# A change to a kernel

A Trainium2 kernel in raw Bass. Each change is traced through the code before it is run; then its result is given, and at the end why.

## The inputs

From the reference program:

~~~python
kernel_name = 'mk_perceiver_d2_seqx_r4_3369b1'
~~~

The reference program's inputs, by name, type and shape:

~~~text
x: float32 [2, 256, 256]
ctx_768: float32 [2, 4096, 192]
L0_xattn_Wq: float32 [256, 1024]
L0_xattn_Wk: float32 [192, 1024]
L0_xattn_Wv: float32 [192, 1024]
L0_xattn_Wo: float32 [1024, 256]
L0_xattn_bo: float32 [256]
L0_xattn_q_down: float32 [256, 32]
L0_xattn_q_up: float32 [32, 1024]
L0_xattn_q_alpha: float32 [1]
L0_xattn_k_down: float32 [192, 32]
L0_xattn_k_up: float32 [32, 1024]
L0_xattn_k_alpha: float32 [1]
L0_xattn_v_down: float32 [192, 32]
L0_xattn_v_up: float32 [32, 1024]
L0_xattn_v_alpha: float32 [1]
L0_xattn_o_down: float32 [1024, 32]
L0_xattn_o_up: float32 [32, 256]
L0_xattn_o_alpha: float32 [1]
L0_xattn_Wk_ipa: float32 [192, 1024]
L0_xattn_Wv_ipa: float32 [192, 1024]
L0_attn_W_in: float32 [1288, 256]
L0_attn_b_in: float32 [1288]
L0_attn_conv_w: float32 [768, 4]
L0_attn_conv_b: float32 [768]
L0_attn_dt_bias: float32 [8]
L0_attn_A_log: float32 [8]
L0_attn_D: float32 [8]
L0_attn_norm_w: float32 [512]
L0_attn_W_out: float32 [256, 512]
L0_attn_b_out: float32 [256]
L0_ffn_gate_w: float32 [8, 256]
L0_ffn_w_gate: float32 [8, 128, 256]
L0_ffn_w_up: float32 [8, 128, 256]
L0_ffn_w_down: float32 [8, 256, 128]
L1_xattn_Wq: float32 [256, 256]
L1_xattn_bq: float32 [256]
L1_xattn_Wk: float32 [192, 256]
L1_xattn_bk: float32 [256]
L1_xattn_Wv: float32 [192, 256]
L1_xattn_bv: float32 [256]
L1_xattn_Wo: float32 [256, 256]
L1_xattn_bo: float32 [256]
L1_xattn_ln_gamma: float32 [256]
L1_xattn_ln_beta: float32 [256]
L1_attn_w_q: float32 [256, 256]
L1_attn_w_k: float32 [256, 256]
L1_attn_w_v: float32 [256, 256]
L1_attn_w_o: float32 [256, 256]
L1_ffn_gate_w: float32 [8, 256]
L1_ffn_beta: float32 [8]
L1_ffn_gate_proj_w: float32 [8, 256, 512]
L1_ffn_up_proj_w: float32 [8, 256, 512]
L1_ffn_down_proj_w: float32 [8, 512, 256]
L1_ffn_shared_gate_w: float32 [1, 256, 512]
L1_ffn_shared_up_w: float32 [1, 256, 512]
L1_ffn_shared_down_w: float32 [1, 512, 256]
~~~

## The kernel

This version passes the check below. Parts that the changes do not touch are left out, as marked.

~~~python
from contextlib import ExitStack
import numpy as np
import concourse.bass as bass
from concourse import mybir
from concourse.alu_op_type import AluOpType as ALU
F32 = mybir.dt.float32
F32R = mybir.dt.float32r
U32 = mybir.dt.uint32
ACT = mybir.ActivationFunctionType
AX = mybir.AxisListType.X
P = 128
B = 2
L = 256
# ... lines 14 to 17 left out
CD = 192
CB = CD - P
N = 4096
KT = N // P
LN_EPS = 1e-5
BANK = 512
class Core:
# ... lines 25 to 30 left out
        self.psum = ctx.enter_context(nc.psum_tensor("psum_banks", [P, 8, BANK], F32))
# ... lines 32 to 34 left out
    def sem(self, ctx, name, lasting=False):
        semaphore = (self.program if lasting else ctx).enter_context(self.nc.semaphore(self.unused(name)))
        if not lasting:
            assert semaphore.num not in self.counted, "a semaphore that hasn't been cleared since its last use"
            self.counted.add(semaphore.num)
        return semaphore
    def clear_semaphores(self):
# ... lines 42 to 44 left out
        with self.nc.Block() as block:
            @block.gpsimd
            def _(pool):
                for first, last in zip(firsts, lasts):
                    pool.sem_clear(range(first, last + 1))
# ... lines 50 to 77 left out
def layernorm_transposed(core, xnT, tag, meanwhile=None, rows=None):
    nc, psum = core.nc, core.psum
# ... lines 80 to 129 left out
PAIRS = H0 // 2
# ... lines 131 to 134 left out
CHUNK = 512
CHUNKS = N // CHUNK
STEPS = KT // 2
# ... lines 138 to 169 left out
def l0_weights(core, w_parts, s, wk, wv, parts_stored):
    nc, psum = core.nc, core.psum
    wq, raw, up, down, alpha = s.wq, s.raw, s.up, s.down, s.alpha
    with ExitStack() as ctx:
# ... lines 174 to 178 left out
        product = core.sem(ctx, "down_up_product")
# ... lines 180 to 183 left out
        with nc.Block() as block:
# ... lines 185 to 190 left out
            def _(pe):
# ... lines 192 to 196 left out
                for j in range(12):
# ... lines 198 to 200 left out
                    pe.matmul(psum[:, 2 + j % 4, :], downT[:, i, :], up[n][:, half * 512:(half + 1) * 512],
                              start=True, stop=True).then_inc(product, 1)
            @block.vector
            def _(dve):
# ... lines 205 to 211 left out
                for j in range(12):
# ... lines 213 to 216 left out
                    dve.wait_ge(product, j + 1)
# ... lines 218 to 235 left out
    nc, psum = core.nc, core.psum
# ... lines 237 to 260 left out
class FirstWeights:
    def __init__(self, core, ctx, w_parts):
        self.w_parts = w_parts
        self.wk_p = core.sbuf(ctx, "wk_pair", [P, 2, SPLITS, P], F32R)
# ... lines 265 to 267 left out
    def load_keys(self, sp, m):
        sp.dma_start(self.wk_p[:, m % 2, :, :].bitcast(F32),
                     self.w_parts[0, :, :, m % PAIRS * P:(m % PAIRS + 1) * P]).then_inc(self.wk_in[m % 2], 16)
    def load_values(self, sp, quad):
        at = quad % QUADS * QW0
        sp.dma_start(self.wv_q[:, :, :].bitcast(F32), self.w_parts[1, :, :, at:at + QW0]).then_inc(self.wv_in, 16)
def own_half(chunk, parity):
    rows = slice(CB, P) if parity == 0 else slice(0, CB)
# ... lines 276 to 281 stand in the diff
    s.wA = core.sbuf(ctx, "w_ipaA", [P, ID0])
    s.wB = core.sbuf(ctx, "w_ipaB", [CB, ID0])
    s.pairs = [(s.tok[b * IPA:(b + 1) * IPA, :], a["ctx_768"][b, N - IPA:N, :]) for b in range(B)]
    s.pairs += [(s.wA[:, :], a["L0_xattn_Wk_ipa"][0:P, :]), (s.wB[:, :], a["L0_xattn_Wk_ipa"][P:CD, :])]
    s.arrived = core.sem(ctx, "ipa_in")
    return s
def l0_last_weights_and_context(core, last, qT, p_ipaT, parts_stored, first_w, tokens, started, cA_hi, cA_lo, cB):
    nc, psum = core.nc, core.psum
    HK = H0 * IPA
    G, SLOTS, STEPS_C = tokens.G, tokens.SLOTS, tokens.STEPS
    tok, wA, wB = last.tok, last.wA, last.wB
    with ExitStack() as ctx:
# ... lines 294 to 299 left out
        top = core.sbuf(ctx, "s_ipa_max", [P, TT * H0])
# ... lines 301 to 305 left out
        k_done = core.sem(ctx, "k_ipa_done")
# ... lines 307 to 313 left out
        turned = core.sem(ctx, "ctx_turned")
        hi_ready = core.sem(ctx, "ctx_hi")
        lo_ready = core.sem(ctx, "ctx_lo")
        def columns_of(i):
            return slice(i * G * P, (i + 1) * G * P)
        with nc.Block() as block:
            @block.sync
            def _(sp):
# ... lines 322 to 325 left out
                for i in range(started, STEPS_C):
                    if i >= SLOTS:
                        sp.wait_ge(turned, i - SLOTS + 1)
# ... lines 329 to 333 left out
            def _(pe):
                def turn(i):
# ... lines 336 to 339 left out
                    turn_tokens(pe, core, 2 * (i % 2), tokens.tok[:, i % SLOTS, :, :]).then_inc(turned, 1)
# ... lines 341 to 351 left out
                done.then_inc(k_done, 1)
# ... lines 353 to 373 left out
            def _(dve):
                def low(i):
# ... lines 376 to 378 left out
                    for parity in range(2):
                        part = low_half(cB, i, parity)
# ... lines 381 to 389 left out
                dve.wait_ge(k_done, 1)
# ... lines 391 to 407 left out
                dve.tensor_reduce(top[:, :], sp, AX, ALU.max).then_inc(soft, 1)
# ... lines 409 to 425 left out
            def _(act):
                for i in range(STEPS_C):
                    act.wait_ge(turned, i + 1)
                    act.activation(cA_hi[:, columns_of(i)], psum[:, 2 * (i % 2), :], ACT.Copy).then_inc(hi_ready, 1)
                    act.activation(cB[:, columns_of(i)], psum[:, 2 * (i % 2) + 1, :], ACT.Copy).then_inc(hi_ready, 1)
# ... lines 431 to 467 left out
class ContextLoads:
    G = 4
    SLOTS = 4
    STEPS = KT // G
    def __init__(self, core, ctx, b):
        self.core, self.b = core, b
# ... lines 474 to 476 left out
        rows = slice(step * self.G * P, (step + 1) * self.G * P)
        slot = step % self.SLOTS
        load_tokens(sp, self.core, self.tok[:, slot, :, :], self.b, rows, self.arrived[slot])
UNITS = B * PAIRS
TWOS = STEPS // 2
FIRST = -1
END = UNITS * TWOS
def keys_at(m, c):
    return (m - 1) * TWOS + c - 2
def first_maxima_at(c, i):
    return max(c - 2, (2 * c + i - 2) // 3 if c > 0 else FIRST)
def spread_at(m):
    return m * TWOS - 2
def high_queries_at(m):
    return (m - 2) * TWOS + 1
def low_queries_at(m):
    return (m - 1) * TWOS + (3 if m % 2 == 0 else -1)
def values_at(quad, c):
    return (2 * quad - 1) * TWOS + c
def values_pieces_up_to(g):
    return sum(values_at(quad, c) <= g for quad in range(1, UNITS // 2) for c in range(TWOS))
# ... lines 498 to 505 stand in the diff
            if (m, c) == (1, 1):
                behind[FIRST].append(("keys", m, c))
# ... lines 508 to 520 stand in the diff
        out += [("keys", 0, c + 1)] * (c + 1 < CHUNKS)
        out += [("max", 0, c, 0), ("max", 0, c, 1)]
        out += [("values", 0, c - 1)] * (c > 0)
    return out
def l0_attention(core, keep, late, first_w, cA_hi, cA_lo, cB, qT, p_ipaT):
    nc, psum = core.nc, core.psum
    QW = 4 * HD0
    PASSES = ((0, cA_hi), (1, cA_hi), (0, cA_lo), (2, cB), (3, cB))
    SUMS = STEPS
# ... lines 530 to 542 stand in the diff
        wk_p, wv_q, wk_in, wv_in = first_w.wk_p, first_w.wv_q, first_w.wk_in, first_w.wv_in
        keys = core.sbuf(ctx, "keys", [P, 2, 2, N], F32R)
        values = core.sbuf(ctx, "values", [P, KT, QW])
        q_hi = core.sbuf(ctx, "q_hi", [P, Q_SLOTS, L], F32R)
        q_lo = core.sbuf(ctx, "q_lo", [P, 2, L], F32R)
        part_max = core.sbuf(ctx, "part_max", [P, 2, 2, CHUNKS])
# ... lines 549 to 551 left out
        last_bias = core.sbuf(ctx, "last_bias", [P, 1])
        probs = core.sbuf(ctx, "probs", [P, SLOTS, 2, 2, L])
        sums = core.sbuf(ctx, "sums", [P, 2, 2, L])
        raw = core.sbuf(ctx, "raw_out", [P, 2, L])
        sem = lambda n: core.sem(ctx, n)
        tok_in = [sem(f"ctx_tok_in{i}") for i in range(4)]
        parts_kept = [sem(f"ctx_parts_kept_b{b}") for b in range(B)]
        q_hi_ready, q_lo_ready = sem("q_hi_ready"), sem("q_lo_ready")
        k_done, v_done = sem("k_done"), sem("v_done")
        k_hi = sem("k_hi")
        k_lo = sem("k_lo")
        v_kept = sem("v_kept")
        widened = sem("ctx_widened")
        turned = sem("ctx_turned")
        ctx_hi, ctx_lo = sem("ctx_hi"), sem("ctx_lo")
        m_done = sem("max_scores_done")
        m_read = sem("max_scores_read")
        max_ready = sem("neg_max_ready")
# ... lines 570 to 591 left out
        def rows(h):
            return slice(HD0 * h, HD0 * (h + 1))
        def columns_of(c):
            return slice(c * CHUNK, (c + 1) * CHUNK)
# ... lines 596 to 603 left out
        with nc.Block() as block:
            @block.sync
            def _(sp):
# ... lines 607 to 616 left out
                def keep_parts(b):
                    for i, part in enumerate((cA_hi, cA_lo, cB)):
                        sp.dma_start(core.context_parts[b, i, :, :], part[:, :].bitcast(F32)).then_inc(parts_kept[b], 16)
                widen_second()
                keep_parts(0)
                for m in range(2, UNITS):
                    sp.wait_ge(k_done, (m - 1) * CHUNKS)
# ... lines 624 to 631 left out
                    if m == PAIRS:
                        sp.wait_ge(parts_kept[0], 48)
                        sp.wait_ge(widened, 32)
                        for c in range(CHUNKS):
                            sp.wait_ge(k_done, (PAIRS - 1) * CHUNKS + c + 1)
                            load_tokens_of_second(c)
                sp.wait_ge(k_done, UNITS * CHUNKS)
                sp.wait_ge(v_done, UNITS // 2 * STEPS)
# ... lines 640 to 648 left out
            def _(pool):
# ... lines 650 to 653 left out
                for n in range(UNITS):
                    if n >= 1:
                        pool.wait_ge(den_done, n)
                    for step in range(1, STEPS - (n == UNITS - 1)):
                        pool.wait_ge(p_ready, n * STEPS + step + 1)
# ... lines 659 to 662 left out
                    if n < UNITS - 1:
                        pool.wait_ge(summed, n * SUMS + STEPS - 1)
                        pool.tensor_tensor(sums[:, :, 0, :], sums[:, :, 0, :], sums[:, :, 1, :], ALU.add).then_inc(summed, 1)
            @block.scalar
            def _(act):
                def prepare(piece, alone=False):
                    kind, bank = piece[0], bank_of(piece, alone)
                    if kind == "keys":
                        _, m, c = piece
                        act.wait_ge(k_done, m * CHUNKS + c + 1)
                        act.activation(keys[:, m % 2, 0, columns_of(c)], psum[:, bank, :], ACT.Copy).then_inc(k_hi, 1)
                    if kind == "values":
                        _, quad, c = piece
                        kept = values[:, 4 * c:4 * c + 4, :].rearrange("p (t two) n -> p two t n", two=2)
                        for parity in range(2):
                            act.wait_ge(v_done, quad * STEPS + 2 * c + parity + 1)
                            act.activation(kept[:, parity, :, :], psum[:, bank + parity, :].rearrange("p (t n) -> p t n", t=2),
                                           ACT.Copy).then_inc(v_kept, 1)
                    if kind in ("turn_a", "turn_b"):
                        c, second = piece[2], kind == "turn_b"
                        act.wait_ge(turned, 2 * c + second + 1)
                        act.activation((cB if second else cA_hi)[:, columns_of(c)], psum[:, bank, :],
                                       ACT.Copy).then_inc(ctx_hi, 1)
                def weights(n, step):
                    bank = 4 + 2 * (step % 2)
                    act.wait_ge(s_done, n * STEPS + step + 1)
                    if n * STEPS + step >= SLOTS:
                        act.wait_ge(pv_done, n * STEPS + step - SLOTS + 1)
                        act.wait_ge(summed, n * SUMS + (max(step - SLOTS, 1) if step >= SLOTS else step - SLOTS))
                    scores = psum[:, bank:bank + 2, :].rearrange("p h (k q) -> p h k q", q=L)
                    if step < STEPS - 1:
                        act.activation(probs[:, step % SLOTS, :, :, :], scores, ACT.Exp, scale=SCALE0).then_inc(p_ready, 1)
# ... lines 695 to 698 left out
                def high_queries(m):
                    q = qT[:, m % PAIRS, m // PAIRS * L:(m // PAIRS + 1) * L]
                    act.activation(q_hi[:, m % Q_SLOTS, :], q, ACT.Copy).then_inc(q_hi_ready, 1)
                def shift_banks(step):
                    m, bank = step // STEPS, 4 + 2 * (step % 2)
# ... lines 704 to 742 left out
            def _(dve):
                def queries_of(n):
                    return qT[:, n % PAIRS, n // PAIRS * L:(n // PAIRS + 1) * L]
                def low_queries(m):
                    if m >= 2:
                        dve.wait_ge(s_done, (m - 1) * STEPS)
# ... lines 749 to 751 left out
                def prepare(piece, alone=False):
                    kind, bank = piece[0], bank_of(piece, alone)
                    if kind == "keys":
                        _, m, c = piece
                        dve.wait_ge(k_hi, m * CHUNKS + c + 1)
                        dve.tensor_tensor(keys[:, m % 2, 1, columns_of(c)], psum[:, bank, :],
                                          keys[:, m % 2, 0, columns_of(c)].bitcast(F32), ALU.subtract).then_inc(k_lo, 1)
                    if kind == "max":
                        _, m, c, i = piece
                        width = CHUNK if c < CHUNKS - 1 else CHUNK - IPA
                        if c == 0 and m >= 1:
                            dve.wait_ge(max_ready, m)
                        dve.wait_ge(m_done, (m * CHUNKS + c) * 2 + i + 1)
                        dve.tensor_reduce(part_max[:, :, i, c], psum[:, bank:bank + 2, 0:width], AX, ALU.max).then_inc(m_read, 1)
                    if kind == "turn_a":
                        c = piece[2]
                        dve.wait_ge(ctx_hi, 2 * c + 1)
                        dve.tensor_tensor(cA_lo[:, columns_of(c)], psum[:, bank, :], cA_hi[:, columns_of(c)].bitcast(F32),
                                          ALU.subtract).then_inc(ctx_lo, 1)
                    if kind == "turn_b":
                        c = piece[2]
                        dve.wait_ge(ctx_hi, 2 * c + 2)
                        for parity in range(2):
                            part = low_half(cB, c, parity)
                            last = dve.tensor_tensor(part, own_half(psum[:, bank, :], parity), part.bitcast(F32), ALU.subtract)
                        last.then_inc(ctx_lo, 1)
                def maxima(m):
                    dve.wait_ge(m_read, (m + 1) * CHUNKS * 2)
# ... lines 780 to 802 left out
                def keep_output_part(step):
# ... lines 804 to 817 left out
                    if step == 6:
                        dve.wait_ge(o_turned, 7)
                        dve.tensor_copy(o.tokA[:, :], psum[:, 0, 0:B * IPA])
                        dve.tensor_copy(o.tokB[:, :], psum[0:CB, 0, B * IPA:2 * B * IPA]).then_inc(o_kept, 1)
# ... lines 822 to 825 left out
                    if step == 8:
                        dve.wait_ge(vT_zeroed, 1)
                        dve.wait_ge(o_turned, 9)
                        own = o.vT[:, :].rearrange("p (j x) -> p j x", j=PAIRS)
# ... lines 830 to 842 left out
                dve.tensor_copy(ident_r[:, :], core.ident[:, :]).then_inc(out_kept, 1)
                low_queries(0)
                for piece in first_pieces():
                    prepare(piece, alone=True)
                maxima(0)
# ... lines 848 to 854 stand in the diff
                    for m in range(1, UNITS):
                        if g == spread_at(m):
                            shifts(m)
                    if g >= TWOS:
                        if 1 <= g % TWOS <= QUARTERS:
                            invert(g // TWOS - 1, g % TWOS - 1)
                        if QUARTERS < g % TWOS <= QUARTERS + 2:
                            scale_raw(g // TWOS - 1, g % TWOS - QUARTERS - 1)
                    for piece in top[g][1:]:
                        prepare(piece)
                    for m in range(1, UNITS):
                        if g == keys_at(m, CHUNKS - 1):
# ... lines 867 to 874 left out
                    if g % TWOS == TWOS - 1 and g > 0:
                        keep_raw(g // TWOS)
# ... lines 877 to 880 left out
            def _(pe):
                def wait_for_bank(piece):
                    kind, m, *at = previous[piece]
                    if kind == "keys":
                        pe.wait_ge(k_lo, m * CHUNKS + at[0] + 1)
                    elif kind == "max":
                        pe.wait_ge(m_read, (m * CHUNKS + at[0]) * 2 + at[1] + 1)
                    elif kind == "spread":
# ... lines 889 to 895 stand in the diff
                    if kind == "keys":
                        _, m, c = piece
                        if alone and c >= 2:
                            pe.wait_ge(k_lo, c - 1)
                        if c == 0:
# ... lines 901 to 909 stand in the diff
                        if not alone:
                            pe.wait_ge(p_ready, 2 * values_at(quad, c) + 4)
                        elif c >= 1:
                            pe.wait_ge(v_kept, 2 * c)
                        if c == 0:
                            pe.wait_ge(wv_in, (quad + 1) * 16)
                        tile = lambda j, parity: slice((4 * c + 2 * j + parity) * P, (4 * c + 2 * j + parity + 1) * P)
                        for j in range(2):
                            for parity in range(2):
                                pe.matmul(psum[:, bank + parity, j * QW:(j + 1) * QW], cB[rows(parity), tile(j, parity)],
                                          wv_q[rows(parity), 3, :], start=j == 0, stop=False)
                        for parity in range(2):
# ... lines 922 to 926 left out
                    if kind == "max":
# ... lines 928 to 930 left out
                        if not alone:
                            pe.wait_ge(m_read, (m * CHUNKS + c) * 2 + i)
                        elif c >= 1:
                            pe.wait_ge(m_read, 2 * (c - 1) + i + 1)
                        pe.wait_ge(k_hi, m * CHUNKS + c + 1)
# ... lines 936 to 938 left out
                        last.then_inc(m_done, 1)
                    if kind in ("turn_a", "turn_b"):
                        c, part = piece[2], cA_lo if kind == "turn_a" else cB
                        pe.wait_ge(tok_in[c % 4], (c // 4 + 1) * 32)
                        for g in range(CHUNK // P):
                            tile = slice(c * CHUNK + g * P, c * CHUNK + (g + 1) * P)
                            last = pe.transpose(psum[:, bank, g * P:(g + 1) * P], part[:, tile].bitcast(F32), core.ident[:, :])
                        last.then_inc(turned, 1)
                def spread_maxima(m):
                    wait_for_bank(("spread", m))
                    pe.wait_ge(max_ready, m + 1)
                    for i in range(2):
                        for h in range(2):
                            at = 2 * h + i
                            last = pe.matmul(psum[:, 0, at * P:(at + 1) * P], neg_max[:, at:at + 1].to_broadcast([P, P]),
                                             ident_r[:, :], start=True, stop=True)
                    last.then_inc(spread, 1)
                def scores(m, step):
                    bank = 4 + 2 * (step % 2)
                    pe.wait_ge(shifted, m * STEPS + step + 1)
                    pe.wait_ge(k_lo, m * CHUNKS + step // 2 + 1)
                    if step == 0:
                        pe.wait_ge(q_lo_ready, m + 1)
                    products = ((0, q_hi[:, m % Q_SLOTS, :]), (0, q_lo[:, m % 2, :]), (1, q_hi[:, m % Q_SLOTS, :]))
                    for k, (part, queries) in enumerate(products):
                        for j in range(2):
                            kt = 2 * step + j
                            for h in range(2):
                                last = pe.matmul(psum[:, bank + h, j * L:(j + 1) * L],
                                                 keys[rows(h), m % 2, part, kt * P:(kt + 1) * P], queries[rows(h), :],
                                                 start=False, stop=False, skip_group_check=True)
                    last.then_inc(s_done, 1)
                def weigh(n, step):
                    pe.wait_ge(p_ready, n * STEPS + step + 1)
                    if n % 2 == 0:
                        pe.wait_ge(v_kept, n // 2 * STEPS + step // 2 * 2 + 2)
                    if step == 0 and n >= 1:
                        pe.wait_ge(raw_kept, n)
                    for j in range(2):
                        kt = 2 * step + j
                        for h in range(2):
                            at = n % 2 * P + HD0 * h
                            last = pe.matmul(psum[rows(h), 3, 0:L], values[:, kt, at:at + HD0],
                                             probs[:, step % SLOTS, h, j, :], start=kt == 0, stop=kt == KT - 1,
# ... lines 983 to 1003 left out
                def output_part(step):
# ... lines 1005 to 1023 left out
                    if step == 7:
                        pe.wait_ge(m_read, UNITS * CHUNKS * 2)
# ... lines 1026 to 1041 left out
                    if step in (10, 11, 12, 13):
# ... lines 1043 to 1050 left out
                        if tt < TT // 2:
                            output_rows(tt, range(PAIRS), False, tt % 2 == 1).then_inc(y_done, 1)
                        else:
                            output_rows(tt, range(PAIRS - 1), False, False)
                for piece in first_pieces():
                    prepare(piece, alone=True)
                spread_maxima(0)
                prepare(("values", 0, CHUNKS - 1), alone=True)
                prepare(("keys", 1, 0))
                pe.wait_ge(m_read, CHUNKS * 2)
                pe.wait_ge(k_lo, CHUNKS)
# ... lines 1062 to 1068 stand in the diff
                        scores(step // STEPS, step % STEPS)
                    for piece in top[g][:1]:
                        prepare(piece)
                    for m in range(1, UNITS):
                        if g == spread_at(m):
                            spread_maxima(m)
                    if g >= 0:
                        for step in (2 * g, 2 * g + 1):
                            weigh(step // STEPS, step % STEPS)
                            if step == 2 * g and len(top[g]) > 2:
                                prepare(top[g][1])
                        if g % TWOS == TWOS - 1:
                            denominators(g // TWOS)
                    for piece in top[g][2 if g >= 0 and len(top[g]) > 2 else 1:]:
                        prepare(piece)
                    for piece in behind[g]:
# ... lines 1085 to 1087 left out
                for tt in range(TT // 2, TT):
                    pe.wait_ge(out_kept, 2 * UNITS + tt - TT // 2)
                    output_rows(tt, (PAIRS - 1,), False, tt % 2 == 1).then_inc(y_done, 1)
    return w_state_space
def l0_cross_attention(core, keep):
# ... lines 1093 to 1095 left out
    with ExitStack() as attention, ExitStack() as late:
# ... lines 1097 to 1099 left out
        cB = core.sbuf(late, "cB", [P, N], F32R, side="right")
# ... lines 1101 to 1123 left out
def turned_weights(core, items, tag, loads):
    nc, psum = core.nc, core.psum
    with ExitStack() as ctx:
        turned = core.sem(ctx, tag + "_w_turned")
        kept = [core.sem(ctx, f"{tag}_w_kept{i}") for i in range(2)]
        with nc.Block() as block:
            @block.tensor
            def _(pe):
                for semaphore, count in loads:
                    pe.wait_ge(semaphore, count)
                for i, (src, dst) in enumerate(items):
# ... lines 1135 to 1137 left out
                    pe.transpose(psum[0:cols, i % 8, 0:rows], src, core.ident[0:rows, 0:rows]).then_inc(turned, 1)
            @block.scalar
            def _(act):
                for i, (src, dst) in enumerate(items):
                    if i % 2 == 0:
                        rows, cols = src.shape
                        act.wait_ge(turned, i + 1)
                        act.activation(dst, psum[0:cols, i % 8, 0:rows], ACT.Copy).then_inc(kept[0], 1)
            @block.vector
            def _(dve):
                for i, (src, dst) in enumerate(items):
                    if i % 2 == 1:
                        rows, cols = src.shape
                        dve.wait_ge(turned, i + 1)
# ... lines 1152 to 1177 left out
    nc, psum = core.nc, core.psum
# ... lines 1179 to 1262 left out
def ssm_scan(core, s):
    nc, psum = core.nc, core.psum
    UNITS = B * SH
# ... lines 1266 to 1381 left out
    nc, psum = core.nc, core.psum
# ... lines 1383 to 1510 left out
def route(core, xnT, w, beta, top, weight, tag, sort=None):
    nc, psum = core.nc, core.psum
    with ExitStack() as ctx:
# ... lines 1514 to 1525 left out
        turned = core.sem(ctx, tag + "_gate_turned")
# ... lines 1527 to 1534 left out
        with nc.Block() as block:
# ... lines 1536 to 1542 left out
            def _(pe):
# ... lines 1544 to 1547 left out
                last.then_inc(turned, 1)
# ... lines 1549 to 1559 left out
            def _(dve):
                dve.wait_ge(turned, 1)
# ... lines 1562 to 1583 left out
                dve.tensor_copy(index_f[:, :, :], index[:, :, 0:top]).then_inc(index_ready, 1)
# ... lines 1585 to 1596 left out
                if top == 2:
                    dve.wait_ge(picked, top * TT)
# ... lines 1599 to 1624 left out
def split_turned_weights(core, rows, tag, loads):
    nc, psum = core.nc, core.psum
    with ExitStack() as ctx:
        turned = core.sem(ctx, tag + "_w_turned")
# ... lines 1629 to 1631 left out
        with nc.Block() as block:
            @block.tensor
            def _(pe):
                for semaphore, count in loads:
                    pe.wait_ge(semaphore, count)
                for i, (sources, hi, lo) in enumerate(rows):
# ... lines 1638 to 1641 left out
                    last.then_inc(turned, 1)
            @block.scalar
            def _(act):
                for i, (sources, hi, lo) in enumerate(rows):
                    act.wait_ge(turned, i + 1)
# ... lines 1647 to 1653 left out
def l0_mixture(core, s, w_l1):
    nc, psum, a = core.nc, core.psum, core.args
    with ExitStack() as ctx:
# ... lines 1657 to 1660 left out
        rows = []
# ... lines 1662 to 1671 left out
        with ExitStack() as late:
# ... lines 1673 to 1685 left out
            turned, chosen_ready = sem("route0_turned"), sem("experts_ident_ready")
# ... lines 1687 to 1692 left out
            with nc.Block() as block:
# ... lines 1694 to 1698 left out
                def _(pe):
# ... lines 1700 to 1725 left out
                    last.then_inc(turned, 1)
# ... lines 1727 to 1744 left out
                def _(act):
# ... lines 1746 to 1751 left out
                    act.wait_ge(turned, 1)
# ... lines 1753 to 1799 left out
MT = M1 // P
# ... lines 1801 to 1832 left out
    s.before = core.sbuf(ctx, "tokens_before", [P, P])
    s.thresholds = core.sbuf(ctx, "tile_thresholds", [P, TT])
    s.tile_number = core.sbuf(ctx, "tile_number", [P, ROUTED])
    s.sums = core.sbuf(ctx, "choice_sums", [P, 4, PAD + CHOICES, EX])
# ... lines 1837 to 1857 left out
def l1_mixture(core, s):
    nc, psum, a = core.nc, core.psum, core.args
    with ExitStack() as ctx:
# ... lines 1861 to 1882 left out
        sem = lambda n: core.sem(ctx, "moe1_" + n)
# ... lines 1884 to 1896 left out
        routed, _ = routed_weights(core)
# ... lines 1898 to 1913 left out
        with nc.Block() as block:
            @block.sync
            def _(sp):
# ... lines 1917 to 1924 left out
                def load_x(first, last, arrived):
                    sp.dma_start(x_slot[:, first:last, :],
                                 s.x_slots[first * P:last * P, :].rearrange("(i p) d -> p i d", p=P)).then_inc(arrived, 16)
# ... lines 1928 to 1943 left out
            def _(pe):
# ... lines 1945 to 1952 left out
                def product(n, bank, which):
                    hi, lo = x_parts(n)
                    slot = lot(n) % 2
                    passes = [(x, w, c) for x, w in ((hi, w_hi), (hi, w_lo), (lo, w_hi)) for c in range(DC)]
                    for k, (x, w, c) in enumerate(passes):
                        if k == 4 and which == 0:
                            if n < SHARED:
                                pe.wait_ge(x_lo_ready, DC)
                            else:
                                pe.wait_ge(xT_lo_ready, n - SHARED + 1)
                        last = pe.matmul(psum[:, bank, :], x[:, c, :], w[:, slot, which, c, :],
                                         start=k == 0, stop=k == len(passes) - 1)
                    return last
                def gate_up(n):
# ... lines 1967 to 1970 left out
                    for which, done in ((0, gate_done), (1, up_done)):
# ... lines 1972 to 1974 left out
                        product(n, 2 * which + n % 2, which).then_inc(done, 1)
# ... lines 1976 to 1990 left out
                def down(n):
# ... lines 1992 to 1997 left out
                    passes = [(h, w, m) for h, w in ((hT_hi, wd_hi), (hT_hi, wd_lo), (hT_lo, wd_hi)) for m in range(MT)]
# ... lines 1999 to 2012 left out
            def _(act):
                def split(lot, part):
# ... lines 2015 to 2017 left out
                    if lot >= 2:
                        act.wait_ge((gate_done, up_done, down_done)[part], last_of(lot - 2) + 1)
                    if part < 2:
                        act.activation(w_hi[:, slot, part, :, :], w_gu[:, raw, part, :, :], ACT.Copy).then_inc(w_hi_ready, 1)
# ... lines 2022 to 2185 left out
GROUPS = H1 // GROUP
# ... lines 2187 to 2191 left out
def l1x_queries(core, s, first):
    nc, psum = core.nc, core.psum
    with ExitStack() as ctx:
# ... lines 2195 to 2201 left out
        q_hi = core.sbuf(ctx, "q1_normed_hi", [P, TT, H1, HD1], F32R)
# ... lines 2203 to 2211 left out
        turned = core.sem(ctx, "q1_turned")
# ... lines 2213 to 2304 left out
def l1x_keys_values(core, b, s, keys, values, inv_norm, k_ready):
    nc, psum = core.nc, core.psum
    G = 4
    SLOTS = C_SLOTS
    cA_hi, cA_lo, cB = (s.c.parts[:, i, :, :] for i in range(3))
    arrived = s.c.arrived[b]
    with ExitStack() as ctx:
        sq = core.sbuf(ctx, "k1_squared", [P, 2, CHUNK])
        norm = core.sbuf(ctx, "k1_norm", [P, KT])
        sem = lambda n: core.sem(ctx, n)
        k_done = sem("k1_done")
        k_hi = sem("k1_hi")
# ... lines 2317 to 2325 left out
        with nc.Block() as block:
# ... lines 2327 to 2348 left out
            def _(pe):
                passes = ((0, cA_hi), (1, cA_hi), (0, cA_lo), (2, cB), (3, cB))
# ... lines 2351 to 2444 left out
        for i, row in enumerate((hi, lo, hi)):
# ... lines 2446 to 2448 left out
def l1x_attention(core, b, s, keys, inv_norm, k_ready):
    nc, psum = core.nc, core.psum
    HALVES = 2 * GROUPS
    STEPS1 = GROUPS * KT
    with ExitStack() as ctx:
        PROB_SLOTS = 3
        probs = core.sbuf(ctx, "probs1", [P, PROB_SLOTS, GROUP, L])
        sem = lambda n: core.sem(ctx, n)
# ... lines 2457 to 2460 left out
        with nc.Block() as block:
# ... lines 2462 to 2476 left out
            def _(act):
                for step in range(STEPS1):
                    kt = step % KT
# ... lines 2480 to 2482 left out
                    bank = 2 + 2 * (step % 3)
# ... lines 2484 to 2486 left out
            def _(pe):
                def scores(step):
                    g, kt = step // KT, step % KT
                    half, at = kt // HT, kt % HT * P
                    if kt % HT == 0:
                        pe.wait_ge(k_ready[half], (g + 1) * PAIR_COPIES * 16)
                    if step >= 3:
                        pe.wait_ge(p_ready, step - 2)
                    for pair in range(2):
                        for h in range(2):
                            rows = slice(GD * h, GD * (h + 1))
                            last = pe.matmul(psum[:, 2 + 2 * (step % 3) + h, pair * L:(pair + 1) * L],
                                             s.k_pairs[rows, half, pair, at:at + P],
                                             s.q_parts[rows, 2 * g + pair, b * L:(b + 1) * L], start=True, stop=True)
                    last.then_inc(s_done, 1)
                def weigh(step):
                    g, kt = step // KT, step % KT
# ... lines 2504 to 2518 left out
def l1x_output(core, s, w_self, w_mixture):
    nc, psum = core.nc, core.psum
    with ExitStack() as ctx:
# ... lines 2522 to 2530 left out
        sem = lambda n: core.sem(ctx, n)
        turned, o_step, o_ready, o_turned, oT_ready = (sem(n) for n in ("o1_turned", "o1_inv_ready", "o1_ready", "o1_back", "o1T_ready"))
# ... lines 2533 to 2606 left out
def l1_cross_attention(core, ctx, first):
# ... lines 2608 to 2629 left out
    with ExitStack() as big:
        keys = core.sbuf(big, "keys1", [P, GROUPS, N], F32R)
# ... lines 2632 to 2654 left out
def l1_self_attention(core, s):
    nc, psum = core.nc, core.psum
    with ExitStack() as ctx:
# ... lines 2658 to 2672 left out
        with ExitStack() as mid:
# ... lines 2674 to 2680 left out
            turned, kept = sem("qk_self_turned"), [sem("qk_self_kept_act"), sem("qk_self_kept_dve")]
# ... lines 2682 to 2684 left out
            def turned_to(r, i):
                side, first = rounds[r]
# ... lines 2687 to 2791 left out
        sem = lambda n: core.sem(ctx, n)
# ... lines 2793 to 2800 left out
        with nc.Block() as block:
# ... lines 2802 to 2810 left out
            def _(pe):
                def scores(i):
                    item, bank = items[i], bank_of(i)
                    if i >= SLOTS:
                        other = items[i - SLOTS]
                        pe.wait_ge(ready[other[0]], count[other])
                    if item[0] == "turn":
                        b = item[1]
                        pe.wait_ge(max_ready, (b + 1) * len(tops[0]))
                        for t in range(QT):
                            last = pe.transpose(psum[0:H1, bank, t * P:(t + 1) * P],
                                                neg_max[:, b * QT + t, :, :].rearrange("p j h -> p (j h)"), core.ident[:, :])
                    else:
                        kind, b, x, y = item
                        g, at = (y, x) if kind == "top" else (x, y)
                        if kind == "exp":
                            pe.wait_ge(neg_in[b], 16 * HEAD_PAIRS)
                        tile, whole = slice(b * L + at * P, b * L + (at + 1) * P), slice(b * L, (b + 1) * L)
                        still, moving = (0, 1) if kind == "top" else (1, 0)
                        for pair in range(2):
                            for h in range(2):
                                rows = slice(GD * h, GD * (h + 1))
                                last = pe.matmul(psum[:, bank + h, pair * L:(pair + 1) * L], turned_parts[rows, still, 2 * g + pair, tile],
                                                 turned_parts[rows, moving, 2 * g + pair, whole], start=True, stop=True)
                    last.then_inc(s_done, 1)
# ... lines 2836 to 2871 left out
            def _(act):
                for i, item in enumerate(items):
                    bank = bank_of(i)
# ... lines 2875 to 2886 left out
            def _(dve):
# ... lines 2888 to 2892 left out
                for i, item in enumerate(items):
                    bank = bank_of(i)
# ... lines 2895 to 2928 left out
        core = Core(nc, ctx, args)
# ... lines 2930 to 2963 left out
~~~

## The check

Each version is built for the chip and then run in the instruction-level simulator with its race detector on. The run must end, and the outputs must be finite and agree with the reference within bounds. A version can fail by a data race, a semaphore race, a deadlock, NaN or inf, wrong values, a read of memory that it has not written, or a refusal by the build. The simulator fills memory that was never written with NaN and refuses most reads of bytes that still belong to an earlier tile.

## Change 1, to the kernel above

~~~diff
--- before.py
+++ after.py
@@ -276,6 +276,10 @@
     return chunk[rows, :].rearrange("p (g two n) -> p g two n", two=2, n=P)[:, :, parity, :]
 def low_half(cB, c, parity):
     return own_half(cB[:, c * CHUNK:(c + 1) * CHUNK], parity)
+def high_half(cB, c, parity):
+    rows = slice(0, CB) if parity == 0 else slice(CB, P)
+    chunk = cB[rows, c * CHUNK:(c + 1) * CHUNK]
+    return chunk.rearrange("p (g two n) -> p g two n", two=2, n=P)[:, :, parity, :]
 def l0_last_tokens(core, ctx):
     a, s = core.args, Tiles()
     s.tok = core.sbuf(ctx, "ipa_tok", [B * IPA, CD])
@@ -498,8 +502,13 @@
 def shifted_behind_values(step):
     g = step // 2 - 2
     return step % 2 == 1 and any(g == values_at(quad, c) for quad in range(1, UNITS // 2) for c in range(TWOS))
+def turned_at(c):
+    return (PAIRS - 2) * TWOS + c
+def beside_next_keys(m, c, i):
+    turned = [turned_at(c) for c in range(CHUNKS)]
+    return i == 1 and m > 1 and c < CHUNKS - 1 and keys_at(m, c) not in turned
 def pieces_of_double_steps():
-    ahead, top, behind = ({g: [] for g in range(FIRST, END)} for _ in range(3))
+    ahead, visit, top, behind = ({g: [] for g in range(FIRST, END)} for _ in range(4))
     for m in range(1, UNITS):
         for c in range(CHUNKS):
             g = max(keys_at(m, c), FIRST)
@@ -508,13 +517,16 @@
             elif (m, c) != (1, 0):
                 ahead[g].append(("keys", m, c))
             for i in range(2):
-                top[g if m > 1 else first_maxima_at(c, i)].append(("max", m, c, i))
+                if beside_next_keys(m, c, i):
+                    visit[g + 1].append(("max", m, c, i))
+                else:
+                    top[g if m > 1 else first_maxima_at(c, i)].append(("max", m, c, i))
     for c in range(CHUNKS):
-        behind[(PAIRS - 2) * TWOS + c] += [("turn_a", 0, c), ("turn_b", 0, c)]
+        behind[turned_at(c)] += [("turn_a", 0, c), ("turn_b", 0, c)]
     for quad in range(1, UNITS // 2):
         for c in range(TWOS):
             behind[values_at(quad, c)] += [("values", quad, c)]
-    return ahead, top, behind
+    return ahead, visit, top, behind
 def first_pieces():
     out = [("keys", 0, 0)]
     for c in range(CHUNKS):
@@ -530,13 +542,13 @@
     QUARTERS = 4
     SLOTS = 4
     Q_SLOTS = 3
-    ahead, top, behind = pieces_of_double_steps()
+    ahead, visit, top, behind = pieces_of_double_steps()
     in_bank0 = [("keys", 0, CHUNKS - 2), ("spread", 0), ("keys", 1, 0)]
     in_bank1 = [("max", 0, CHUNKS - 1, 0)]
     for g in range(FIRST, END):
         in_bank0 += ahead[g] + [("spread", m) for m in range(1, UNITS) if g == spread_at(m)]
         in_bank0 += [piece for piece in behind[g] if piece[0] in ("turn_a", "keys")]
-        in_bank1 += top[g] + [piece for piece in behind[g] if piece[0] == "turn_b"]
+        in_bank1 += visit[g] + top[g] + [piece for piece in behind[g] if piece[0] == "turn_b"]
     previous = {**dict(zip(in_bank0[1:], in_bank0)), **dict(zip(in_bank1[1:], in_bank1))}
     wide = nc.dram_tensor("ctx_second_wide", (N, 2 * P), F32, kind="Internal").ap()
     with ExitStack() as ctx:
@@ -848,7 +860,7 @@
                 shifts(0)
                 prepare(("keys", 1, 0))
                 for g in range(FIRST, END):
-                    for piece in ahead[g] + top[g][:1]:
+                    for piece in visit[g] + ahead[g] + top[g][:1]:
                         prepare(piece)
                     if g >= END - TWOS:
                         keep_output_part(2 * (g % TWOS))
@@ -889,7 +901,20 @@
                         pe.wait_ge(shift_ready, m + 1)
                     else:
                         pe.wait_ge(ctx_lo, 2 * at[0] + (2 if kind == "turn_b" else 1))
-                def prepare(piece, alone=False):
+                def fifth_pass(m, c, parity):
+                    out = psum[:, 0, :].rearrange("p (g two n) -> p g two n", two=2, n=P)[:, :, parity, :]
+                    return pe.matmul(out, wk_p[rows(parity), m % 2, 3, :], high_half(cB, c, parity),
+                                     start=False, stop=parity == 1)
+                def wait_for_maximum(piece):
+                    _, m, c, i = piece
+                    wait_for_bank(piece)
+                    pe.wait_ge(m_read, (m * CHUNKS + c) * 2 + i)
+                    pe.wait_ge(k_hi, m * CHUNKS + c + 1)
+                def maximum(piece, h):
+                    _, m, c, i = piece
+                    return pe.matmul(psum[:, 1 + h, :], q_hi[rows(h), m % Q_SLOTS, i * P:(i + 1) * P],
+                                     keys[rows(h), m % 2, 0, columns_of(c)], start=True, stop=True)
+                def prepare(piece, alone=False, beside=None):
                     kind, bank = piece[0], bank_of(piece, alone)
                     if not alone and kind != "values":
                         wait_for_bank(piece)
@@ -901,9 +926,16 @@
                             pe.wait_ge(wk_in[m % 2], (m // 2 + 1) * 16)
                         if m == PAIRS:
                             pe.wait_ge(ctx_lo, 2 * c + 2)
-                        for k, (part, operand) in enumerate(PASSES):
+                        passes = PASSES if beside is None else PASSES[:4]
+                        for k, (part, operand) in enumerate(passes):
                             last = pe.matmul(psum[:, bank, :], wk_p[:, m % 2, part, :], operand[:, columns_of(c)],
                                              start=k == 0, stop=k == len(PASSES) - 1)
+                        if beside is not None:
+                            wait_for_maximum(beside)
+                            fifth_pass(m, c, 0)
+                            maximum(beside, 1)
+                            maximum(beside, 0).then_inc(m_done, 1)
+                            last = fifth_pass(m, c, 1)
                         last.then_inc(k_done, 1)
                     if kind == "values":
                         _, quad, c = piece
@@ -1062,7 +1094,7 @@
                 for g in range(FIRST, END):
                     next_two = (2 * g + 2, 2 * g + 3) if g < END - 1 else ()
                     for piece in ahead[g]:
-                        prepare(piece)
+                        prepare(piece, beside=visit[g][0] if visit[g] else None)
                     if g >= END - TWOS:
                         output_part(2 * (g % TWOS))
                     for step in next_two:
~~~

### Trace

1. Hunks.
- `high_half` is new: a view of cB, rows 0:64 for parity 0 and 64:128 for parity 1, shape [64, 2, 128].
- `turned_at` and `beside_next_keys` are new. `pieces_of_double_steps` gains `visit`, and some ("max", m, c, 1) move from `top[g]` to `visit[g+1]`.
- `in_bank1` now begins each g with `visit[g]`.
- DVE prepares `visit[g] + ahead[g] + top[g][:1]`.
- PE gains `fifth_pass` (bank 0), `wait_for_maximum` and `maximum` (banks 1, 2), plus a `beside` branch in `prepare` that touches k_done and m_done.
- The PE loop passes `beside=visit[g][0]`.

2. Arithmetic of the fifth pass. `low_half` uses `own_half`: parity 0 has lows in rows 64:128 and parity 1 has them in rows 0:64. The highs are therefore rows 0:64 and 64:128, exactly `high_half`. The old pass `(3, cB)` multiplied all 128 rows by one weight set although the halves swap with parity, so part 3 must hold the same weights in both halves. `values` agrees: it takes `cB[rows(parity), tile(j, parity)]` with `wv_q[rows(parity), 3, :]`, highs only. The new form drops part 3 times the context's low part. If part 3 is the low part of the weights, this is a low-times-low term that `values` drops too, so the error is tiny.

3. Coverage and shapes. `psum[:, 0, :]` split as (g=2, two=2, n=128) with one parity gives [128, 2, 128], or 256 columns. The moving view is [64, 2, 128] and the stationary one [64, 128]. Parities 0 and 1 together cover 512 columns once. Output stays in one bank, and partitions come from dim 0 only. The operands are the same F32R tiles as before.

4. Accumulation. `passes` is `PASSES[:4]`; k=0 has start=True over the whole bank, and stop compares with 4, so it is never set there. The two fifth passes have start=False, and the second has stop=True. Every column's bit is set by k=0, so both add. The `start=True` of `maximum` clears bits only in banks 1 and 2. Could the first half's missing stop matter? On hardware stop has no effect. In `values`, `start=j == 0` on columns 0:256 opens a bank whose j=1 columns are written with start=False and no skip flag, which suggests groups are kept per bank. Then the stop on bank 0 closes it. Residual doubt stays with the check.

5. Row tiles. The order is fifth(0): rows 0:64, bank 0; max h=1: rows 64:128, bank 2; max h=0: rows 0:64, bank 1; fifth(1): rows 64:128, bank 0. Can the two bank 0 writes from different row tiles overlap? Max h=0 uses fifth(0)'s row tile and starts before fifth(1), since the Trainium skill's tensor engine page says matmuls start and complete in program order. Max h=1 with 512 columns also occupies rows 64:128 between them, against 256 columns in fifth(0). Neighbouring half-row instructions always go to different banks. The preceding full pass uses all rows, so it cannot run beside fifth(0).

6. Does every visit find a key piece? `keys_at(m, c) = (m-1)*8 + c - 2`. For m=2, c=0, g=6: max(2,0,1) goes to `visit[7]`, and `ahead[7]` holds keys(2,1). A middle trip, m=3, c=4: g=18, `visit[19]`, keys(3,5). Last: m=UNITS-1, c=6 goes to g+1=(UNITS-2)*8+5, where `ahead` has keys(UNITS-1, 7). Each such g has one key and at most one visit, so `visit[g][0]` is complete. c=7 is kept in `top`.

7. Order of maxima. At g=7 bank 1 carries max(2,0,1), max(2,1,0). The previous entry was max(2,0,0), at g=6. So counts remain (m,c,0), (m,c,1), (m,c+1,0). PE before max(2,0,1) waits m_read ≥ 33; DVE made 33 at g=6 by `top[6][:1]`. DVE then waits m_done ≥ 34, and max(2,1,0) waits m_read ≥ 34. For c=7 the list is visit (6,1), top (7,0), (7,1), and `maxima(m)` waits 16(m+1), after all of them.

8. Turns. Let T=(PAIRS-2)*8. Keys at T..T+7 keep i=1 in `top`. `visit[T]` gets max(PAIRS-1,1,1), whose keys sit at T-1, before the first turn_b. keys(PAIRS,1) is at T+7, excluded, so `visit[T+8]` is empty. No turn_b lands between a (m,c,0) and a visited (m,c,1). `wait_for_bank` then follows DVE's order.

9. Deadlock between PE, DVE and ACT. PE at g=7 holds keys(2,1) unfinished until `m_read >= 33` and `k_hi >= 17`. DVE's 33 belongs to g=6, and ACT's k_hi 17 is keys(2,0), also g=6. DVE at g=7 first awaits m_done 34, which PE raises before k_done. DVE only afterwards waits k_hi for keys(2,1). If DVE took keys first it would need PE and ACT progress; no cycle appears. keys(2,1) itself follows spread(1) in bank 0 (spread_at(1)=6), released by the shifts of g=6 as before. The ACT loop is left out; nothing in the diff alters its lists `ahead` and `behind`.

10. Data of the moved maximum. keys hi chunk c is guarded by `pe.wait_ge(k_hi, m * CHUNKS + c + 1)`. The q_hi arrival was met by the earlier (m,c,0). Slot m%3 is rewritten only by unit m+3, at (m+1)*8+1, well after the visit near (m-1)*8. Keys slot m%2 is rewritten by unit m+2, 16 double steps later and after a k_done that follows in PE order. DVE's reduce reads 512 columns for c<7, and `maximum` writes 512 in each of banks 1 and 2.

11. k_done and m_done. m_done is on max h=0, issued after h=1; in-order completion covers both. k_done is on fifth(1), covering fifth(0) and the four passes. SP's reload of `wk_p` waits `(m-1) * CHUNKS`, and its reuse of context chunks waits k_done of that chunk, so both cover the new reads.

12. List lengths. For m>1 `top[g]` shrinks to one or stays two; `len(top[g]) > 2` arises only for unit 1, unchanged. `top[g][1:]` on DVE and PE agree. Unit 0 and `alone` calls have beside=None. The last TWOS steps have no visits, so output parts keep their banks.

13. Weighing. No certain fault is met. The riskiest access is fifth(1) into bank 0 from the other row tile than fifth(0), closed by `maximum(beside, 0)` standing between them in fifth(0)'s row tile. Second is the half-bank stop, which rests on per-bank groups. The forecast is that the version will pass.

Verdict before the run: it passes the check (chance of passing: 82 in 100).

### Result

The version failed with a data race.

~~~text
PsumBankConflict: PSUM bank conflict (core 0): PE WRITE(psum_banks) and the earlier PE WRITE(psum_banks) both use PSUM bank 0, partitions 0-31, and nothing orders them: the earlier instruction is PE instruction #720 and engine PE is only synchronized with PE instructions through #707. PSUM collision: two Tensor Engine matmuls from different row tiles (stationary operands at SBUF partitions 0 and 64, tiling mode 64x128) write the same PSUM bank quadrant (partitions 0-127 and 0-127) without ordering. The PE array runs different row tiles of one tiling mode concurrently; on trn2 this is NRT error 1004 (PSUM_COLLISION) at 4 or more fp32 columns per matmul and silently wrong sums at 1-2 columns.
Prior Instruction I-5740 :  PE Matmult wait:S[k_hi]>=17 out=[dt.float32@psum_banks_set:[[4096, 128], [256, 2], [1, 128]]] in=[dt.float32r@cB_set+512:[[4096, 64], [256, 2], [1, 128]], dt.float32r@wk_pair_set+384:[[1024, 64], [1, 128]]] start_tensor_calc=False stop_tensor_calc=False tile_size=(64, 128) tile_position=(0, 0) 
Current Instruction I-5743 :  PE Matmult out=[dt.float32@psum_banks_set+128:[[4096, 128], [256, 2], [1, 128]]] in=[dt.float32r@cB_set+262784:[[4096, 64], [256, 2], [1, 128]], dt.float32r@wk_pair_set+65920:[[1024, 64], [1, 128]]] start_tensor_calc=False stop_tensor_calc=True tile_size=(64, 128) tile_position=(64, 0)  update:S[k_done]++1
~~~

## Trying a fix

Both lines of the message are `fifth_pass` writes to bank 0. The earlier, I-5740 (PE #720), is parity 0 at row tile (0, 0); its `S[k_hi]>=17` is 2 * 8 + 0 + 1, the maximum (2, 0, 1). Its `cB_set+512` is chunk 1, so the key piece is (2, 1). The current one, I-5743, is parity 1 at row tile (64, 0). `maximum(beside, 1)` and `maximum(beside, 0)` stand between them, but PE had waited only for its instructions through #707. The change split the full-row fifth pass; step 5 took issue order for separation. A repair can make PE wait for a completion at or after parity 0's. `m_done` already rises with `maximum(beside, 0)`, so waiting for its count, here 34, needs no new semaphore. The printed `values` and `scores` matmuls keep one row half per bank.

~~~diff
--- before.py
+++ after.py
@@ -936,4 +936,5 @@
                             maximum(beside, 1)
                             maximum(beside, 0).then_inc(m_done, 1)
+                            pe.wait_ge(m_done, (beside[1] * CHUNKS + beside[2]) * 2 + beside[3] + 1)
                             last = fifth_pass(m, c, 1)
                         last.then_inc(k_done, 1)
~~~

The wait sees the completion of `maximum(beside, 0)`, and matmuls complete in program order, so parity 0 is done before parity 1 starts. The count is that maximum's own: 34 for (2, 0, 1). All its producers precede the wait on PE, and the next `m_done` increment follows it, so neither a deadlock nor a semaphore race appears. A hidden fault in the half-bank accumulation or in a later visit is the remaining risk, and a modest one. Chance of passing: 88 in 100.

The patched version passed the check.

The run confirms that a PE wait on `m_done` between the halves closes the race; the patched version was not run on a chip. It cures the fault, but orders more than needed: the second half now waits for both `maximum` matmuls too, so its overlap with `maximum(beside, 0)` is given up. An increment of a semaphore of its own on `fifth_pass(m, c, 0)`, with a PE wait on it before `fifth_pass(m, c, 1)`, would order the halves without waiting for the last `maximum`.

## Why change 1 failed

The rule is in the message and in the PSUM page of the Trainium skill: different row tiles may not access one bank at the same time, and software must synchronize them. Disjoint columns do not help, because bank and quadrants are the same. Before the change the fifth pass used all rows, so the five passes of a key piece did not write bank 0 from different row tiles.

On a chip it is unclear. The measured collisions give 1004 at four or more columns, but here a 512-column `maximum(beside, 1)` on I-5743's own row tile probably delays it past the 256-column I-5740. That is timing, not a guarantee, and was not run.

The trace in hindsight. Step 5 went wrong. It asked the right question, then closed it with "Max h=0 uses fifth(0)'s row tile and starts before fifth(1)" and "Neighbouring half-row instructions always go to different banks". The tensor engine page of the Trainium skill also says that matmuls in different row groups run concurrently, about 4 ns apart, so starts and ends in order still allow overlap. The streaming lengths it used are a timing estimate. The check wants an explicit drain between the halves, or PE to wait on a semaphore raised by the first half, by a matmul that completes after it, or by another engine that has itself waited for one of these.

The printed lines showed this: `fifth_pass(m, c, 0)` carries no increment, `rows(parity)` changes the row tile, bank 0 stays fixed, and no wait stands between the halves. Step 13 named this pair as the riskiest access but accepted the same closing.

The counts in steps 6 to 10 hold when recounted. Step 4's doubt about the half-bank stop did not come true: the patched version keeps `stop=parity == 1` and passes.

To carry over. When matmuls from different row tiles of one tiling mode write the same quadrants of one PSUM bank, look for a semaphore that PE waits on, or an explicit drain, before the second tile's matmul. A semaphore serves if it is raised by the first tile's matmul, by a later one that completes after it, or by another engine that has itself waited for one of these. PE program order and matmuls placed between them do not count without such a wait or an explicit drain.
